# A change to a kernel

A Trainium2 kernel in raw Bass. Each change is traced through the code before it is run; then its result is given, and at the end why.

## The inputs

From the reference program:

~~~python
kernel_name = 'mk_vit_tower_d1_tok_img256_r4_a4190f'
~~~

The reference program's inputs, by name, type and shape:

~~~text
x: float32 [128, 64, 64, 3]
L0_tok_fc0_w: float32 [3, 32]
L0_tok_fc0_b: float32 [32]
L0_tok_ln0_g: float32 [32]
L0_tok_ln0_b: float32 [32]
L0_tok_w1r: float32 [4, 32, 32, 12, 12]
L0_tok_w1i: float32 [4, 32, 32, 12, 12]
L0_tok_w2r: float32 [4, 32, 32, 12, 12]
L0_tok_w2i: float32 [4, 32, 32, 12, 12]
L0_tok_conv_w: float32 [4, 32, 32]
L0_tok_conv_b: float32 [4, 32]
L0_tok_ln_g: float32 [4, 32]
L0_tok_ln_b: float32 [4, 32]
L0_tok_fc1_w: float32 [32, 128]
L0_tok_fc1_b: float32 [128]
L0_tok_fc2_w: float32 [128, 64]
L0_tok_fc2_b: float32 [64]
L0_tok_fc3_w: float32 [64, 1]
L0_tok_fc3_b: float32 [1]
L0_attn_ln_gamma: float32 [64]
L0_attn_ln_beta: float32 [64]
L0_attn_Wq: float32 [64, 64]
L0_attn_bq: float32 [64]
L0_attn_Wk: float32 [64, 64]
L0_attn_bk: float32 [64]
L0_attn_Wv: float32 [64, 64]
L0_attn_bv: float32 [64]
L0_attn_Wpos: float32 [64, 64]
L0_attn_bpos: float32 [64]
L0_attn_Wo: float32 [64, 64]
L0_attn_bo: float32 [64]
L0_attn_u_bias: float32 [1, 4, 1, 16]
L0_attn_v_bias: float32 [1, 4, 1, 16]
L0_ffn_attention_mask: float32 [8, 1, 1, 1024]
L0_ffn_wr: float32 [64, 1]
L0_ffn_br: float32 [1]
L0_ffn_w1: float32 [64, 256]
L0_ffn_b1: float32 [256]
L0_ffn_w2: float32 [256, 64]
L0_ffn_b2: float32 [64]
~~~

## The kernel

This version passes the check below. Parts that the changes do not touch are left out, as marked.

~~~python
from contextlib import ExitStack
import numpy as np
import concourse.bass as bass
from concourse import mybir
F32 = mybir.dt.float32
BF16 = mybir.dt.bfloat16
ALU = mybir.AluOpType
ACT = mybir.ActivationFunctionType
AX_X = mybir.AxisListType.X
P = 128
NIMG = 128
S = 64
PIX = S * S
C = 32
IG = P // C
G = 4
BI = G * IG
LAYERS = 4
M1 = M2 = 12
MODES = M1 * M2
HR = 4
Q = 4
# ... lines 23 to 27 left out
CH = 512
NCH = PIX // CH
# ... lines 30 to 32 left out
def wait_alone(engine, semaphore, value, passed):
    engine.wait_ge(semaphore, value)
    engine.sem_inc(passed, 1)
def wide(psum, j):
    return psum[:, NF * j:NF * j + 2 * NF]
def constants():
# ... lines 39 to 62 left out
    idft_y = np.zeros((4, M2, 2, 4, S), f8)
# ... lines 64 to 87 left out
def tokenizer(nc, ctx, a, tokens, batches):
    def sb(name, shape, dt=F32):
        return ctx.enter_context(nc.sbuf_tensor(name, shape, dt))
    def sem(name):
        return ctx.enter_context(nc.semaphore(name))
    bank = [ctx.enter_context(nc.psum_tensor(f"bank{i}", [P, 2, CH], F32)) for i in range(4)]
    def bk(n):
        return bank[n // 2][:, n % 2, :]
# ... lines 96 to 98 left out
    ym = sb("ym", [P, 2, C, MODES // Q])
    th = sb("th", [P, 4, CH])
    ya = sb("ya", [P, M2, S, 2])
    xa = sb("xa", [P, M2, P])
    xg = sb("xg", [P, HR, M1, M2])
    yg = sb("yg", [P, 2, Q * HR * M1 // Q, M2])
# ... lines 105 to 107 left out
    zt = sb("zt", [96, S // 4, P])
# ... lines 109 to 120 left out
    idft_x, idft_y = sb("idft_x", [96, 256]), sb("idft_y", [96, 256])
# ... lines 122 to 137 left out
    conv_bd = xa[:, 0:LAYERS, :]
    wi_raw = h[:].rearrange("p g n -> p (g n)")[:, 0:2 * C * MODES].rearrange("p (f n) -> p f n", f=2)
    scr_x = a["scr_x"]
    scr_y = a["scr_y"]
    scr_w = a["scr_w"]
    setup_in, setup_v, setup_mm = sem("setup_in"), sem("setup_v"), sem("setup_mm")
    pe_passed = sem("pe_passed")
    setup_g, eps_set, conv_in = sem("setup_g"), sem("eps_set"), sem("conv_in")
# ... lines 146 to 149 left out
    t2_mm, t2_cp, b_mm, b_cp = sem("t2_mm"), sem("t2_cp"), sem("b_mm"), sem("b_cp")
# ... lines 151 to 154 left out
    ym_out, yg_in = sem("ym_out"), [sem("yg_in0"), sem("yg_in1")]
    yt_mm, yt_cp, d_mm, d_cp = sem("yt_mm"), sem("yt_cp"), sem("d_mm"), sem("d_cp")
# ... lines 157 to 163 left out
    NT, NA, NT2, NB = NCH, 4, 3, 2
    MQ = MODES // Q
    MC = CH // (2 * C)
    NMIX = -(-MQ // MC)
    NMV, NMA = (NMIX + 1) // 2, NMIX // 2
# ... lines 169 to 178 stand in the diff
        for half, n in enumerate(("L0_tok_w1i", "L0_tok_w2i")):
            sp.dma_start(wi_raw[:, half, :], a[n].rearrange("l i o x y -> (l i) (o x y)")).then_inc(wi_in, 16)
        consts = [(ident, "k_ident"), (dft_y, "k_dft_y"), (dft_x, "k_dft_x"), (idft_x, "k_idft_x"),
                  (idft_y, "k_idft_y"), (blk, "k_blk"), (centre, "k_centre"), (ones_v, "k_ones_v"),
# ... lines 183 to 189 left out
        with nc.allow_non_contiguous_dma(reason="a few small weights"):
            for i in range(IG):
                rows = slice(C * i, C * (i + 1))
                sp.dma_start(f1_rep[rows, :], a["L0_tok_fc1_w"]).then_inc(setup_in, 16)
                sp.dma_start(conv_rep[rows, :].rearrange("o (l c) -> o l c", l=LAYERS),
                             a["L0_tok_conv_w"].rearrange("l o c -> o l c")).then_inc(setup_in, 16)
                sp.dma_start(cb_raw[rows, 0:1], col(a["L0_tok_fc0_b"])).then_inc(setup_in, 16)
                sp.dma_start(cb_raw[rows, 1:NORMS], a["L0_tok_conv_b"].rearrange("l c -> c l")).then_inc(setup_in, 16)
                sp.dma_start(gam[rows, 0:1], col(a["L0_tok_ln0_g"])).then_inc(setup_in, 16)
                sp.dma_start(bet[rows, 0:1], col(a["L0_tok_ln0_b"])).then_inc(setup_in, 16)
                sp.dma_start(gam[rows, 1:NORMS], a["L0_tok_ln_g"].rearrange("l c -> c l")).then_inc(setup_in, 16)
                sp.dma_start(bet[rows, 1:NORMS], a["L0_tok_ln_b"].rearrange("l c -> c l")).then_inc(setup_in, 16)
            for n in range(IG * RO):
                sp.dma_start(f0_rep[3 * n:3 * n + 3, :], a["L0_tok_fc0_w"]).then_inc(setup_in, 16)
            for i in range(2):
                rows = slice(HID2 * i, HID2 * (i + 1))
                sp.dma_start(f3_rep[rows, :], a["L0_tok_fc3_w"]).then_inc(setup_in, 16)
                sp.dma_start(b2[rows, :], col(a["L0_tok_fc2_b"])).then_inc(setup_in, 16)
# ... lines 208 to 210 left out
        def load_mix(layer):
            for half, (wr, wi) in enumerate((("L0_tok_w1r", "L0_tok_w1i"), ("L0_tok_w2r", "L0_tok_w2i"))):
                for ri, pair in enumerate(((wr, wi), (wi, wr))):
                    rows = slice(64 * half + 32 * ri, 64 * half + 32 * ri + 32)
                    for ro in range(2):
                        if ri == 1 and ro == 0:
                            w = scr_w[half, layer] if isinstance(layer, int) else (
                                scr_w[half, bass.ds(layer, 1)].rearrange("l i o m -> (l i) o m"))
                        else:
                            w = a[pair[ro]][layer].rearrange("i o x y -> i o (x y)")
                        sp.dma_start(mix_w[rows, ro, :, :], w).then_inc(w_in, 16)
        def layer_dmas(L, it, nxt):
            for g in range(G):
                sp.wait_ge(b_cp, L * (G * NB) + (g + 1) * NB)
                sp.dma_start(scr_x[IG * g:IG * (g + 1)].rearrange("i c m -> (i c) m"),
                             xg[:].rearrange("p a b c -> p (a b c)")).then_inc(xg_out, 16)
                sp.wait_ge(xg_out, L * (G * 16) + (g + 1) * 16)
                for hr in range(HR):
                    sp.dma_start(xm[C * hr:C * (hr + 1), hr // 2, IG * g:IG * (g + 1), :],
                                 scr_x[IG * g:IG * (g + 1), :, MODES * hr:MODES * (hr + 1)]
# ... lines 231 to 246 stand in the diff
            sp.wait_ge(w_neg, half + 1)
            sp.dma_start(scr_w[half].rearrange("l i o m -> (l i) (o m)"), wi_raw[:, half, :]).then_inc(neg_out, 16)
        sp.wait_ge(neg_out, 2 * 16)
        load_mix(0)
        sp.wait_ge(xm_zero, 1)
        with sp.Fori(0, batches) as it:
            for g in range(G):
                sp.dma_start(xin[:, g, :, :], a["x"][bass.ds(it * BI + g * IG, IG)]
                             .rearrange("i x y c -> i (x y c)").rearrange("i (q r) -> q i r", q=P)).then_inc(x_in, 16)
            with sp.Fori(0, LAYERS - 1) as l:
                layer_dmas(it * LAYERS + l, it, l + 1)
            layer_dmas(it * LAYERS + LAYERS - 1, it, 0)
            for g in range(G):
                for u in range(2):
                    sp.wait_ge(m3_cp, it * (G * 2) + g * 2 + u + 1)
                    for i in range(2):
                        sp.dma_start(tokens[it * BI + g * IG + 2 * u + i].rearrange("(b q n) -> q b n", b=2, q=4),
# ... lines 264 to 267 left out
    def _(pe):
        mm = nc.tensor.matmul
        nset = 13 + 8 * IG + IG * RO + 4 + 2
        pe.wait_ge(setup_in, nset * 16)
        pe.wait_ge(setup_v, 5)
        for layer in range(LAYERS):
            mm(bk(0)[:, P * layer:P * (layer + 1)], conv_bd[:, layer, :], centre[:], start=True, stop=True)
        mm(bk(1)[:, 0:NORMS], centre[:], cb_raw, start=True, stop=True).then_inc(setup_mm, 1)
        pe.wait_ge(setup_v, 7)
        def variance(M, g, n):
            pe.wait_ge(sq_done, M * (G * 4) + g * 4 + n + 1)
            for k in (2 * n, 2 * n + 1):
                q = k % 4
                m = mm(bk(2 + k // 4)[32 * q:32 * q + 32, :], ones_v[:], sq[:, n % 2, CH * (k % 2):CH * (k % 2 + 1)],
                       start=True, stop=True)
            m.then_inc(var_mm, 1)
        def spread(M, g, k):
# ... lines 285 to 288 left out
            mm(bk(4 + k % 2), selb[:, k % 4, :], high[:, k // 4, :], start=True, stop=True).then_inc(bc_mm, 1)
        def norm(M, first, front, product, squares_last):
            first(0)
            for g in range(G):
                front(g)
                for c in range(NCH):
                    if c >= 2:
                        pe.wait_ge(y_cp, M * (G * NCH) + g * NCH + c - 1)
                    product(g, c)
                    if not squares_last and c % 2 and c >= 3:
                        variance(M, g, (c - 3) // 2)
                    if g and c >= 4:
                        spread(M, g - 1, 2 * c - 8)
                        spread(M, g - 1, 2 * c - 7)
                if squares_last:
                    for n in range(3):
                        variance(M, g, n)
                if g < G - 1:
# ... lines 307 to 312 stand in the diff
                if g or c >= 2:
                    pe.wait_ge(t_cp, L * (G * NT) + g * NT + c - 1)
                for j in range(4):
                    m = pe.transpose(bk(c % 2)[:, P * j:P * (j + 1)], h[:, g, CH * c + P * j:CH * c + P * (j + 1)],
                                     ident[:])
                m.then_inc(t_mm, 1)
            def along_y(g, c):
# ... lines 320 to 322 left out
                for j in range(4):
                    m = mm(wide(bk(6 + (c // 2) % 2), 4 * (c % 2) + j), th[:, c % 4, P * j:P * (j + 1)], dft_y[:],
# ... lines 325 to 327 left out
            def along_x(g):
# ... lines 329 to 340 left out
                else:
                    pe.wait_ge(b_cp, L * (G * NB) + g * NB)
                for c in range(NB):
                    pe.wait_ge(t2_cp, L * (G * NT2) + g * NT2 + 2 + c)
                    for j in range(6):
                        m = mm(wide(bk(2 + c), j), xa[:, 6 * c + j, :], dft_x[:], start=True, stop=True)
# ... lines 347 to 349 left out
            for g in range(G):
# ... lines 351 to 354 left out
                    if g == 1:
                        spread(M - 1, G - 1, c)
                if g < G - 1:
# ... lines 358 to 368 stand in the diff
                        pe.wait_ge(mix_v, L * NMV + n // 2 + 1)
# ... lines 370 to 376 stand in the diff
            def first(g):
                pe.wait_ge(yr_cp, L * G + g + 1)
                for c in range(NY):
                    for j in range(3):
# ... lines 381 to 388 stand in the diff
                    if c >= 2:
                        pe.wait_ge(d_cp, L * (G * ND) + g * ND + c - 1)
                    elif g and c == 0:
                        pe.wait_ge(y_cp, M * (G * NCH) + g * NCH)
                    for j in range(2):
# ... lines 394 to 401 stand in the diff
                        pe.wait_ge(zt_cp, L * (G * NZ) + g * NZ + c - 1)
                    for j in range(4):
                        k = 4 * c + j
                        m = pe.transpose(bk(6 + c % 2)[0:96, P * j:P * (j + 1)],
# ... lines 406 to 419 stand in the diff
            def first0(g):
                pe.wait_ge(xr_cp, it * G + g + 1)
                for o in range(4):
# ... lines 423 to 425 left out
            def product0(g, c):
                if c == 0:
                    pe.wait_ge(xt_cp, it * G + g + 1)
                for j in range(4):
                    r = 4 * c + j
                    m = mm(bk(c % 2)[:, P * j:P * (j + 1)], f0[:, r % RO, :], xt[:, r // RO, :],
                           start=True, stop=True)
                m.then_inc(y_mm, 1)
            norm(M0, first0, lambda g: None, product0, True)
            with pe.Fori(0, LAYERS) as l:
                layer_body(it * LAYERS + l, it * NORMS + l + 1, conv_l[:])
            for g in range(G):
# ... lines 438 to 442 left out
                for n in range(NM + 2):
                    if n < NM:
# ... lines 445 to 449 left out
                        for i in range(2):
                            m = mm(bk(2 * (n % 2) + i), f1[:, 2 * u + i, :], h[:, g, CH * k:CH * (k + 1)],
# ... lines 452 to 474 left out
    def _(dve):
# ... lines 476 to 489 left out
        v.scalar_tensor_tensor(out=f0_rep, in0=f0_sum.broadcast_to([96, C]), scalar=-1.0 / C, in1=f0_rep,
                               op0=ALU.mult, op1=ALU.add).then_inc(setup_g, 1)
# ... lines 492 to 529 left out
        def norm(M, before, front, copy_out):
            before(0)
            for g in range(G):
                front(g)
                if g:
                    stat_step(M, g - 1, 0)
                    stat_step(M, g - 1, 1)
                for c in range(NCH):
                    dve.wait_ge(y_mm, M * (G * NCH) + g * NCH + c + 1)
                    copy_out(g, c).then_inc(y_cp, 1)
                    if g and c + 2 < NST:
                        stat_step(M, g - 1, c + 2)
                    if c == 3 and g < G - 1:
                        before(g + 1)
                    if g and c >= 4:
                        scale(M, g - 1, 2 * c - 8)
                        scale(M, g - 1, 2 * c - 7)
        def layer_body(L, M, bias):
# ... lines 548 to 550 left out
            for g in range(G):
# ... lines 552 to 564 left out
                for c in range(NB):
                    dve.wait_ge(b_mm, L * (G * NB) + g * NB + c + 1)
                    if g and c == 0:
                        dve.wait_ge(xg_out, L * (G * 16) + g * 16)
                    v.tensor_copy(xg[:, :, :, 6 * c:6 * c + 6].rearrange("p h x y -> p y h x"),
                                  bk(2 + c)[:, 0:288].rearrange("p (y h x) -> p y h x", y=6, h=HR)
                                  ).then_inc(b_cp, 1)
            for c in range(0, NMIX, 2):
# ... lines 573 to 579 stand in the diff
            def front(g):
                for c in range(ND):
                    dve.wait_ge(d_mm, L * (G * ND) + g * ND + c + 1)
# ... lines 583 to 589 stand in the diff
                     h[:, g, :].rearrange("p (q r) -> p r q", r=32)[:, 4 * c:4 * c + 4, :],
                     bk(c % 2).rearrange("p (r q) -> p r q", r=4), cb[:, 0:1], None, ALU.add))
            with dve.Fori(0, LAYERS) as l:
# ... lines 593 to 595 left out
            for g in range(G):
# ... lines 597 to 599 left out
                for u in range(2):
# ... lines 601 to 604 left out
                    v.tensor_scalar(tok, bank[3][:, :, :], b3[:, 0:1], None, ALU.add).then_inc(m3_cp, 1)
            dve.wait_ge(tok_out, it * (G * 2 * 32) + G * 2 * 32)
    @block.scalar
    def _(act):
        s = nc.scalar
        nset = 13 + 8 * IG + IG * RO + 4 + 2
        act.wait_ge(setup_in, nset * 16)
        s.activation(epst[:], ident[:, 0:1], ACT.Copy, bias=EPS, scale=0.0).then_inc(eps_set, 1)
        act.wait_ge(eps_set, 1)
        act.wait_ge(setup_v, 7)
        def copy(dst, src):
            return s.activation(dst, src, ACT.Copy)
        def estimate(M, g):
            act.wait_ge(var_mm, M * (G * 4) + (g + 1) * 4)
            s.activation(rstd[:], bank[1][:, :, :], ACT.Abs_reciprocal_sqrt, bias=epst[:, 0:1]).then_inc(rs_done, 1)
        def final(M, g, n, func, gamma, beta):
            act.wait_ge(z_done, M * (G * NCH) + g * NCH + 4 * n + 4)
            hh = h[:, g, 2048 * n:2048 * (n + 1)]
            s.activation(hh, hh, func, bias=beta, scale=gamma).then_inc(h_done, 1)
        def norm(M, front, rest, func, gamma, beta, squares_last):
            front(0)
            for g in range(G):
                if g:
                    estimate(M, g - 1)
                rest(g)
                for n in range(4):
                    act.wait_ge(y_cp, M * (G * NCH) + g * NCH + (NCH if squares_last else 2 * n + 2))
                    if n >= 2:
                        act.wait_ge(var_mm, M * (G * 4) + g * 4 + n - 1)
                    s.activation(sq[:, n % 2, :], h[:, g, 1024 * n:1024 * (n + 1)], ACT.Square).then_inc(sq_done, 1)
                    if n == 3 and g < G - 1:
                        front(g + 1)
                    if g and n >= 2:
                        final(M, g - 1, n - 2, func, gamma, beta)
        def layer_weights(L, l, M):
# ... lines 640 to 642 left out
            copy(cb_l[:], cb[:, l + 1:l + 2] if isinstance(l, int) else cb[:, bass.ds(l + 1, 1)]).then_inc(conv_in, 1)
        def layer_body(L, l, M, pending, func):
            layer_weights(L, l, M)
            estimate(M - 1, G - 1)
            for g in range(G):
# ... lines 648 to 651 left out
                for c in range(NT2):
                    act.wait_ge(t2_mm, L * (G * NT2) + g * NT2 + c + 1)
                    copy(xa[:, 4 * c:4 * c + 4, :].rearrange("p a b -> p (a b)"), bk(4 + c % 2)).then_inc(t2_cp, 1)
# ... lines 655 to 662 left out
            for c in range(1, NMIX, 2):
                act.wait_ge(mix_mm, L * NMIX + c + 1)
                copy(*mixed(c)).then_inc(mix_a, 1)
            def front(g):
# ... lines 667 to 676 left out
        with act.Fori(0, batches) as it:
            def front0(g):
                act.wait_ge(x_in, it * (G * 16) + G * 16)
                copy(xr[:], xin[:, g, :, :].rearrange("p i (o r) -> p o i r", o=4)).then_inc(xr_cp, 1)
                act.wait_ge(xt_mm, it * G + g + 1)
                copy(xt[:].rearrange("p a b -> p (a b)"), bk(6)[0:96, :]).then_inc(xt_cp, 1)
# ... lines 683 to 690 left out
            for g in range(G):
# ... lines 692 to 694 left out
                for n in range(NM + 1):
# ... lines 696 to 699 left out
                    if n:
                        act.wait_ge(m2_mm, it * (G * NM) + g * NM + n)
                        s.activation(g2[:, (n - 1) % 2, :], bk(4 + (n - 1) % 2), ACT.Gelu, bias=b2[:, 0:1]
                                     ).then_inc(m2_done, 1)
D = 64
HEADS, HD, HP = 4, 16, 32
MAX_REL = 30
TL = 8
ROUNDS = NIMG // (2 * TL)
RT = TL * P
FH = 4 * D
KEPT = S // 2 - 1
def attention_constants():
    f4 = np.float32
    pos = np.arange(2 * MAX_REL + 1, dtype=f4)[:, None]
    div = np.exp(np.arange(0, D, 2, dtype=f4) * f4(-np.log(10000.0) / D)).astype(f4)
    ang = (pos * div).astype(f4)
    enc = np.stack([np.sin(ang), np.cos(ang)], -1).reshape(-1, D)
# ... lines 718 to 720 left out
    before = (np.arange(S)[None, :] < t[:, None])
    out = dict(k_enc=enc_t, k_before=before)
    return {k: np.ascontiguousarray(v, np.float32) for k, v in out.items()}
def attention_and_ffn(nc, ctx, a, tokens, out):
    def sb(name, shape, dt=F32):
        return ctx.enter_context(nc.sbuf_tensor(name, shape, dt))
    def sem(name):
        return ctx.enter_context(nc.semaphore(name))
    bank = [ctx.enter_context(nc.psum_tensor(f"pbank{i}", [P, 2, CH], F32)) for i in range(4)]
    def bk(n):
        return bank[n // 2][:, n % 2, :]
    ident, blk, before = sb("ident2", [P, P]), sb("blk2", [P, IG]), sb("before", [P, S])
    enc_t = sb("enc_t", [D + 1, 2 * S - 1])
    w_p, bias_uv = sb("w_p", [P, 5, D + 1]), sb("bias_uv", [P, 2])
    w_t = sb("w_t", [D + 1, 5, P])
    wo_p, wo_t = sb("wo_p", [D, HEADS, HP]), sb("wo_t", [P, D])
    pos_t, pos_bd = sb("pos_t", [P, 2 * S - 1]), sb("pos_bd", [P, HEADS, 2 * S - 1])
    rows = sb("rows", [P, 5, D])
    br = sb("br", [P, 1])
# ... lines 740 to 746 stand in the diff
    q, k = sb("q", [P, RT]), sb("kk", [P, RT])
    val = sb("val", [S, 2 * TL, P])
    att = sb("att", [P, HEADS, TL, S])
    stat = sb("stat", [P, 2, HEADS, TL])
    att_t = sb("att_t", [S, TL, HEADS, P])
    ctx_t = sb("ctx_t", [P, RT])
    h4, x5 = sb("h4", [P, TL, D]), sb("x5", [P, TL, D])
    w, coef = sb("wgt", [P, TL]), sb("coef", [P, TL])
    above, same = sb("above", [P, TL, S]), sb("same", [P, TL, S])
    hid = sb("hid", [P, 2, 2, CH])
    scr_p = a["scr_p"]
    tok_v = tokens.rearrange("i (t d) -> (i t) d", d=D).rearrange("(n p) d -> p n d", p=P)
    out_v = out.rearrange("i t d -> (i t) d").rearrange("(n p) d -> p n d", p=P)
    pos_v = scr_p.rearrange("i t m -> (i t) m").rearrange("(n p) m -> p n m", p=P)
    s2_in, s2_zero, s2_v, s2_mm = sem("s2_in"), sem("s2_zero"), sem("s2_v"), sem("s2_mm")
    a_in, a_x, a_xt, a_xtc, a_q, a_qc, a_var, a_rs = (sem("a_in"), sem("a_x"), sem("a_xt"), sem("a_xtc"), sem("a_q"),
# ... lines 763 to 771 stand in the diff
    @block.sync
    def _(sp):
        col = lambda v: v.rearrange("(c o) -> c o", o=1)
        for t, n in ((ident, "k_ident"), (blk, "k_blk"), (before, "k_before"), (enc_t, "k_enc")):
            sp.dma_start(t[:], a[n]).then_inc(s2_in, 16)
        sp.wait_ge(s2_zero, 4)
        with nc.allow_non_contiguous_dma(reason="a few small weights"):
            for n, (wn, bn) in enumerate((("Wq", "bq"), ("Wq", "bq"), ("Wk", "bk"), ("Wv", "bv"), ("Wpos", "bpos"))):
                for hd in range(HEADS):
                    dst = slice(HP * hd, HP * hd + HD)
                    src = slice(HD * hd, HD * hd + HD)
                    sp.dma_start(w_p[dst, n, 0:D], a["L0_attn_" + wn][src, :]).then_inc(s2_in, 16)
                    sp.dma_start(w_p[dst, n, D:D + 1], col(a["L0_attn_" + bn])[src, :]).then_inc(s2_in, 16)
# ... lines 785 to 790 left out
            for n, v in enumerate((a["L0_attn_ln_gamma"], a["L0_attn_ln_beta"], a["L0_attn_bo"],
                                   a["L0_ffn_wr"].rearrange("d o -> (d o)"), a["L0_ffn_b2"])):
                sp.dma_start(rows[:, n, :], v.rearrange("(a d) -> a d", a=1).broadcast_to([P, D])).then_inc(s2_in, 16)
            sp.dma_start(br[:], a["L0_ffn_br"].rearrange("(a b) -> a b", a=1).broadcast_to([P, 1])).then_inc(s2_in, 16)
            sp.dma_start(w1[:], a["L0_ffn_w1"]).then_inc(s2_in, 16)
            sp.dma_start(w2[:], a["L0_ffn_w2"].rearrange("(n p) d -> p n d", p=P)).then_inc(s2_in, 16)
            sp.dma_start(fb1[:], a["L0_ffn_b1"].rearrange("(n p) -> p n", p=P)).then_inc(s2_in, 16)
        with sp.Fori(0, ROUNDS) as o:
            sp.dma_start(ht[:], tok_v[:, bass.ds(o * TL, TL), :]).then_inc(a_in, 16)
            wait_alone(sp, a_x, o + 1, sp_passed)
        for n in range(S // TL):
            sp.wait_ge(p_v, 2 * (n + 1))
            sp.wait_ge(p_a, 2 * (n + 1))
# ... lines 804 to 815 stand in the diff
        pe.wait_ge(s2_in, NSET * 16)
        pe.wait_ge(s2_v, 1)
        for n in range(5):
            pe.transpose(bk(n // 4)[0:D + 1, P * (n % 4):P * (n % 4 + 1)], w_p[:, n, :], ident[:])
        pe.transpose(bk(2)[:, 0:D], wo_p[:].rearrange("p a b -> p (a b)"), ident[0:D, 0:D]).then_inc(s2_mm, 1)
        pe.wait_ge(s2_v, 3)
        mm(bk(3)[:, 0:2 * S - 1], w_t[:, 4, :], enc_t[:], start=True, stop=True).then_inc(s2_mm, 1)
        pe.wait_ge(s2_v, 5)
        def transposes(src, done):
            for n in range(TL):
                m = pe.transpose(bk(n // 4)[0:D, P * (n % 4):P * (n % 4 + 1)], src[:, n, :], ident[:])
            m.then_inc(done, 1)
        with pe.Fori(0, ROUNDS) as o:
            wait_alone(pe, a_x, o + 1, pe_passed)
            transposes(xa, a_xt)
            pe.wait_ge(a_xtc, o + 1)
            for n in range(2):
                m = mm(bk(2 + n), w_t[:, 1, :], x_t[:, CH * n:CH * (n + 1)], start=True, stop=True)
            m.then_inc(a_q, 1)
        pe.wait_ge(a_qc, ROUNDS)
        for t in range(S):
# ... lines 837 to 839 left out
            m = mm(bk(c % 8)[:, 256 * (t % 2):256 * (t % 2) + 256], qv[:, :, t], pos_bd[:, :, S - 1 - t:2 * S - 1 - t],
                   start=True, stop=True)
            if t % 2:
                m.then_inc(p_mm, 1)
# ... lines 844 to 852 stand in the diff
            m.then_inc(s["qk_mm"], 1)
            for n in range(2 * TL):
                b = (6, 7, 0, 1)[n // 4]
                m = mm(bk(b)[0:S, P * (n % 4):P * (n % 4 + 1)], x_t[:, S * n:S * (n + 1)], w_t[:, 3, :],
                       start=True, stop=True)
            m.then_inc(s["val_mm"], 1)
            pe.wait_ge(s["q_c"], o + 1)
            pe.wait_ge(s["k_c"], o + 1)
            for n in range(2 * TL):
                for hd in range(HEADS):
                    r = slice(HP * hd, HP * (hd + 1))
                    m = mm(bk(2 + hd)[S * (n % 2):S * (n % 2) + S, S * (n // 2):S * (n // 2) + S],
                           q[r, S * n:S * (n + 1)], k[r, S * n:S * (n + 1)], start=True, stop=True)
            m.then_inc(s["score_mm"], 1)
            pe.wait_ge(s["att_n"], o + 1)
            wait_alone(pe, s["val_c"], o + 1, pe_passed)
            for n in range(TL):
# ... lines 870 to 872 left out
                if n == 3:
                    m.then_inc(s["at_mm0"], 1)
            m.then_inc(s["at_mm1"], 1)
            pe.wait_ge(s["at_c0"], o + 1)
            wait_alone(pe, s["at_c1"], o + 1, pe_passed)
            for n in range(2 * TL):
                for hd in range(HEADS):
                    m = mm(bk(n // 8)[HP * hd:HP * (hd + 1), S * (n % 8):S * (n % 8) + S], val[:, n, HP * hd:HP * (hd + 1)],
# ... lines 881 to 883 left out
            for n in range(TL):
                m = mm(bk(6)[:, D * n:D * (n + 1)], ctx_t[:, P * n:P * (n + 1)], wo_t[:], start=True, stop=True)
            m.then_inc(s["wo_mm"], 1)
            wait_alone(pe, s["x5_ready"], o + 1, pe_passed)
            transposes(x5, s["x5t_mm"])
            pe.wait_ge(s["w_ready"], o + 1)
            for n in range(TL):
                m = pe.transpose(bk(4 + n // 4)[:, P * (n % 4):P * (n % 4 + 1)], w[:, n:n + 1].broadcast_to([P, P]),
                                 ident[:])
            m.then_inc(s["wt_mm"], 1)
# ... lines 894 to 900 stand in the diff
            for n in range(TL):
                for c in range(2):
                    m = mm(bk(7)[:, D * n:D * (n + 1)], hid[:, n // 4, c, P * (n % 4):P * (n % 4 + 1)], w2[:, c, :],
                           start=(c == 0), stop=(c == 1))
            m.then_inc(s["y2_mm"], 1)
    def per_token(v, width=D):
        return v.rearrange("p (n a) -> p n a", a=1).broadcast_to([P, TL, width])
    def per_feature(v):
        return v.rearrange("p (a d) -> p a d", a=1).broadcast_to([P, TL, v.shape[-1]])
    @block.vector
    def _(dve):
# ... lines 912 to 914 left out
        v.memset(x_t[D:D + 1, :], 1.0).then_inc(s2_zero, 1)
        dve.wait_ge(s2_in, NSET * 16)
        v.tensor_tensor(w_p[:, 0:2, D], w_p[:, 0:2, D], bias_uv[:], ALU.add).then_inc(s2_v, 1)
        dve.wait_ge(s2_mm, 1)
        v.tensor_copy(w_t[:, 0:4, :].rearrange("p a b -> p (a b)"), bk(0)[0:D + 1, :])
        v.tensor_copy(w_t[:, 4, :], bk(1)[0:D + 1, 0:P]).then_inc(s2_v, 1)
        v.tensor_copy(wo_t[:], bk(2)[:, 0:D]).then_inc(s2_v, 1)
# ... lines 922 to 935 left out
        def normalise(link, dst, src, var_ready, rs_ready, nth):
            total, var, est, u = (ln_s[:, n, :] for n in range(4))
            link(v.reduce_sum(total, src, AX_X))
            link(v.scalar_tensor_tensor(out=dst, in0=per_token(total), scalar=-1.0 / D, in1=src, op0=ALU.mult,
                                        op1=ALU.add))
            link(v.tensor_tensor(tmp[:], dst, dst, ALU.mult))
            link(v.reduce_sum(total, tmp[:], AX_X))
            v.tensor_scalar(var, total, 1.0 / D, EPS, ALU.mult, ALU.add).then_inc(var_ready, 1)
            dve.wait_ge(rs_ready, nth)
            link(v.tensor_tensor(u, var, est, ALU.mult))
            link(v.scalar_tensor_tensor(out=u, in0=u, scalar=-0.5, in1=est, op0=ALU.mult, op1=ALU.mult))
            link(v.scalar_tensor_tensor(out=est, in0=u, scalar=1.5, in1=est, op0=ALU.add, op1=ALU.mult))
            return v.tensor_tensor(dst, dst, per_token(est), ALU.mult)
        def inputs(link, var_ready, rs_ready, base, ready):
            link(normalise(link, xa[:], ht[:], var_ready, rs_ready, base + 1))
            link(normalise(link, xa[:], xa[:], var_ready, rs_ready, base + 2))
            link(v.tensor_tensor(xa[:], xa[:], per_feature(rows[:, 0, :]), ALU.mult))
            v.tensor_tensor(xa[:], xa[:], per_feature(rows[:, 1, :]), ALU.add).then_inc(ready, 1)
        STEPS_A = 17
        with dve.Fori(0, ROUNDS) as o:
            link = Chain(s["seq_a"], o, STEPS_A)
            dve.wait_ge(a_in, o * 16 + 16)
            inputs(link, a_var, a_rs, o * 2, a_x)
            dve.wait_ge(a_xt, o + 1)
            assert link.n == STEPS_A
        for c in range(0, S // 2, 2):
            n = c // 4
            if n >= 2 and c % 4 == 0:
                dve.wait_ge(p_out[n % 2], 16 * (n // 2))
# ... lines 965 to 976 stand in the diff
            dve.wait_ge(s["pos_ld"], o * 16 + 16)
            for hd in range(HEADS):
                link(v.tensor_tensor(att[:, hd, :, :], bk(2 + hd).rearrange("p (n t) -> p n t", t=S),
                                     pos_in[:, :, S * hd:S * (hd + 1)], ALU.add))
# ... lines 981 to 983 left out
            def per_row(x):
                return x.rearrange("p (n a) -> p n a", a=1).broadcast_to([P, HEADS * TL, S])
            link(v.tensor_reduce(top, att_v, AX_X, ALU.max))
            v.tensor_tensor(att_v, att_v, per_row(top), ALU.subtract).then_inc(s["shifted"], 1)
            dve.wait_ge(s["exp_c"], o + 1)
            link(v.reduce_sum(total, att_v, AX_X))
            link(v.reciprocal(top, total))
            v.tensor_tensor(att_v, att_v, per_row(top), ALU.mult).then_inc(s["att_n"], 1)
            dve.wait_ge(s["at_mm1"], o + 1)
            v.tensor_copy(att_t[:, 4:6, :, :].rearrange("p a h t -> p (a h t)").rearrange("p (a b) -> p a b", a=2),
# ... lines 994 to 1002 stand in the diff
            v.tensor_scalar(w[:], w[:], br[:, 0:1], None, ALU.add).then_inc(s["w_ready"], 1)
            link(v.tensor_tensor(h4[:], h4[:], x5[:], ALU.add))
            dve.wait_ge(s["w_ready"], o + 1)
            dve.wait_ge(s["wt_mm"], o + 1)
            for i in range(2):
                r = slice(S * i, S * (i + 1))
                others = bank[2][r, :, :].rearrange("p a b -> p (a b)").rearrange("p (n c j) -> p n c j", c=2, j=S)[:, :, i, :]
                own = w[r, :].rearrange("p (n a) -> p n a", a=1).broadcast_to([S, TL, S])
                link(v.tensor_tensor(above[r, :, :], others, own, ALU.is_gt))
                link(v.tensor_tensor(same[r, :, :], others, own, ALU.is_equal))
            link(v.tensor_tensor(same[:], same[:], per_feature(before[:]), ALU.mult))
            link(v.tensor_tensor(above[:], above[:], same[:], ALU.add))
            link(v.reduce_sum(coef[:], above[:], AX_X))
            link(v.scalar_tensor_tensor(out=coef[:], in0=coef[:], scalar=KEPT - 0.5, in1=w[:], op0=ALU.is_lt,
                                        op1=ALU.mult))
# ... lines 1018 to 1025 stand in the diff
        f = nc.scalar
        act.wait_ge(s2_v, 5)
        def copy(dst, src):
            return f.activation(dst, src, ACT.Copy)
        def estimate(var_ready, rs_ready, nth):
            act.wait_ge(var_ready, nth)
            f.activation(ln_s[:, 2, :], ln_s[:, 1, :], ACT.Abs_reciprocal_sqrt).then_inc(rs_ready, 1)
        with act.Fori(0, ROUNDS) as o:
# ... lines 1034 to 1040 stand in the diff
        for c in range(1, S // 2, 2):
            n = c // 4
            if n >= 2 and c % 4 == 1:
                act.wait_ge(p_out[n % 2], 16 * (n // 2))
# ... lines 1045 to 1055 stand in the diff
            copy(val[:, 0:8, :].rearrange("p a b -> p (a b)").rearrange("p (a b) -> p a b", a=2), bank[3][0:S, :, :])
            copy(val[:, 8:16, :].rearrange("p a b -> p (a b)").rearrange("p (a b) -> p a b", a=2), bank[0][0:S, :, :]
                 ).then_inc(s["val_c"], 1)
            act.wait_ge(s["shifted"], o + 1)
            av = att[:].rearrange("p h n t -> p (h n t)")
            f.activation(av, av, ACT.Exp, scale=float(HD) ** -0.5).then_inc(s["exp_c"], 1)
            act.wait_ge(s["at_mm0"], o + 1)
            copy(att_t[:, 0:2, :, :].rearrange("p a h t -> p (a h t)").rearrange("p (a b) -> p a b", a=2),
                 bank[3][0:S, :, :])
            copy(att_t[:, 2:4, :, :].rearrange("p a h t -> p (a h t)").rearrange("p (a b) -> p a b", a=2),
# ... lines 1066 to 1074 stand in the diff
                    m = f.activation(hid[:, c, n, :], bk(2 - 2 * c + n), ACT.Gelu_apprx_tanh, bias=fb1[:, n:n + 1])
                m.then_inc(s["hid_c"], 1)
# ... lines 1077 to 1083 stand in the diff
        tokenizer(nc, ctx, a, tokens, NIMG // BI)
    with ExitStack() as ctx:
        attention_and_ffn(nc, ctx, a, tokens, out)
def kernel(**inputs):
# ... lines 1088 to 1091 left out
    given = {n: np.ascontiguousarray(v) for n, v in inputs.items()}
    for name, array in {**given, **constants(), **attention_constants()}.items():
        arrays[f"in_{name}"] = array
        aps[name] = nc.dram_tensor(f"in_{name}", array.shape, mybir.dt.from_np(array.dtype), kind="ExternalInput").ap()
    out = nc.dram_tensor("out_0", (NIMG, S, S), F32, kind="ExternalOutput").ap()
# ... lines 1097 to 1099 left out
~~~

## The check

Each version is built for the chip and then run in the instruction-level simulator with its race detector on. The run must end, and the outputs must be finite and agree with the reference within bounds. A version can fail by a data race, a semaphore race, a deadlock, NaN or inf, wrong values, a read of memory that it has not written, or a refusal by the build. The simulator fills memory that was never written with NaN and refuses most reads of bytes that still belong to an earlier tile. The race detector takes semaphore waits and drains, with what follows from them, as order. Queue order serves between TensorE's matmuls and transposes, except in the row-tile case below; on another engine it does not order a compute instruction's write after an earlier compute instruction's read, whatever the distance. It also counts as data races, when nothing orders them, two engines on one PSUM bank and 32-partition quadrant, reads included; two matmuls from different row tiles of one tiling mode into one bank and quadrant; and two Pool instructions in which different Q7 cores both read or both write the same 16 partitions, the cores being counted from each operand's start partition. A wait on an engine's compute instruction covers its earlier compute instructions. Most reads of SBUF or PSUM bytes last written under another tensor's name are refused, padding included.

## Change 1, to the kernel above

~~~diff
--- before.py
+++ after.py
@@ -169,10 +169,12 @@
     NY, ND, NZ = 2, 3, 4
     NST = 5
     NM = 2 * NCH
+    def product_bank(g, c):
+        return 2 + c if g == 0 and c < 4 else c % 2
     def mixed(c):
         n = min(MC, MQ - c * MC)
         return (ym[:, :, :, c * MC:c * MC + n].rearrange("p r c m -> p m (r c)"),
-                bk(c % 4)[:, 0:2 * C * n].rearrange("p (m n) -> p m n", m=n))
+                bk(c % 2)[:, 0:2 * C * n].rearrange("p (m n) -> p m n", m=n))
     block = ctx.enter_context(nc.Block())
     @block.sync
     def _(sp):
@@ -231,16 +233,16 @@
                                  .rearrange("i c m -> c i m")).then_inc(xm_in, 16)
             sp.wait_ge(mix_v, L * NMV + NMV)
             sp.wait_ge(mix_a, L * NMA + NMA)
-            for q in range(Q):
-                sp.dma_start(scr_y[:, q].rearrange("i f r c m -> f i (r c m)"),
-                             ym[32 * q:32 * (q + 1), :, :, :].rearrange("p r c m -> p (r c m)")).then_inc(ym_out, 16)
-            sp.wait_ge(ym_out, L * (Q * 16) + Q * 16)
+            for ri in range(2):
+                sp.dma_start(scr_y[:, ri].rearrange("n i c m -> n i (c m)"),
+                             ym[:, ri, :, :].rearrange("p c m -> p (c m)")).then_inc(ym_out, 16)
+            sp.wait_ge(ym_out, L * (2 * 16) + 2 * 16)
             for g in range(G):
                 if g >= 2:
                     sp.wait_ge(yr_cp, L * G + g - 1)
-                for i in range(IG):
-                    sp.dma_start(yg[C * i:C * (i + 1), g % 2, :, :].rearrange("p (n x) y -> p n (x y)", x=M1 // Q),
-                                 scr_y[IG * g + i].rearrange("q f r c m -> c (q f r) m")).then_inc(yg_in[g % 2], 16)
+                sp.dma_start(yg[:, g % 2, :, :].rearrange("p (n x) y -> p n (x y)", x=M1 // Q),
+                             scr_y[:, :, IG * g:IG * (g + 1)].rearrange("n r i c m -> (i c) (n r) m")
+                             ).then_inc(yg_in[g % 2], 16)
                 if g == 1:
                     load_mix(nxt)
         for half in range(2):
@@ -307,6 +309,8 @@
                     first(g + 1)
                 variance(M, g, 3)
         def layer_body(L, M, layer_conv):
+            def pointwise(g, c):
+                mm(bk(product_bank(g, c)), layer_conv, h[:, g, CH * c:CH * (c + 1)], start=True, stop=False)
             def turn(g, c):
                 if c == 0:
                     pe.wait_ge(h_done, M * (G * 2) - G * 2 + (g + 1) * 2)
@@ -358,11 +362,15 @@
                     turn(g + 1, 0)
                     turn(g + 1, 1)
                 along_x(g)
+            pe.wait_ge(conv_in, L + 1)
+            pe.wait_ge(b_cp, L * (G * NB) + G * NB)
+            for c in range(4):
+                pointwise(0, c)
             pe.wait_ge(xm_in, L * (G * HR * 16) + G * HR * 16)
             wait_alone(pe, w_in, L * (8 * 16) + 8 * 16, pe_passed)
             for c in range(NMIX):
-                if c >= 4:
-                    n = c - 4
+                if c >= 2:
+                    n = c - 2
                     if n % 2:
                         pe.wait_ge(mix_a, L * NMA + n // 2 + 1)
                     else:
@@ -370,7 +378,7 @@
                 for j in range(min(MC, MQ - c * MC)):
                     for q in range(Q):
                         k = q * MQ + c * MC + j
-                        m = mm(bk(c % 4)[32 * q:32 * (q + 1), 2 * C * j:2 * C * (j + 1)],
+                        m = mm(bk(c % 2)[32 * q:32 * (q + 1), 2 * C * j:2 * C * (j + 1)],
                                xm[:, :, :, k].rearrange("p a b -> p (a b)"),
                                mix_w[:, :, :, k].rearrange("p a b -> p (a b)"), start=True, stop=True)
                 m.then_inc(mix_mm, 1)
@@ -381,8 +389,6 @@
                         m = mm(bk(6 + c)[0:96, P * j:P * (j + 1)],
                                yr[:, 3 * c + j, :, :].rearrange("p a b -> p (a b)"), centre[:], start=True, stop=True)
                     m.then_inc(yt_mm, 1)
-            def pointwise(g, c):
-                mm(bk(c % 2), layer_conv, h[:, g, CH * c:CH * (c + 1)], start=True, stop=False)
             def front(g):
                 for c in range(ND):
                     pe.wait_ge(yt_cp, L * (G * NY) + g * NY + (2 * c + 1) // 3 + 1)
@@ -394,8 +400,9 @@
                         m = mm(bk(c % 2)[:, 256 * j:256 * j + 256], yt[:, 2 * c + j, :], idft_x[:],
                                start=True, stop=True)
                     m.then_inc(d_mm, 1)
-                pe.wait_ge(d_cp, L * (G * ND) + g * ND + 2)
-                pointwise(g, 1)
+                if g:
+                    pe.wait_ge(d_cp, L * (G * ND) + g * ND + 2)
+                    pointwise(g, 1)
                 pe.wait_ge(d_cp, L * (G * ND) + (g + 1) * ND)
                 for c in range(NZ):
                     if c >= 2:
@@ -406,14 +413,13 @@
                                          zx[:, 4 * k:4 * k + 4, :].rearrange("p x r -> p (x r)"), ident[:])
                     m.then_inc(zt_mm, 1)
             def product(g, c):
-                if c != 1:
+                if c != 1 and (g or c >= 4):
                     pointwise(g, c)
                 pe.wait_ge(zt_cp, L * (G * NZ) + g * NZ + c // 2 + 1)
                 for j in range(2):
-                    m = mm(bk(c % 2)[:, 256 * j:256 * j + 256], zt[:, 2 * c + j, :], idft_y[:],
+                    m = mm(bk(product_bank(g, c))[:, 256 * j:256 * j + 256], zt[:, 2 * c + j, :], idft_y[:],
                            start=False, stop=(j == 1))
                 m.then_inc(y_mm, 1)
-            pe.wait_ge(conv_in, L + 1)
             norm(M, first, front, product, False)
         with pe.Fori(0, batches) as it:
             M0 = it * NORMS
@@ -573,7 +579,7 @@
                 dve.wait_ge(mix_mm, L * NMIX + c + 1)
                 v.tensor_copy(*mixed(c)).then_inc(mix_v, 1)
             def before(g):
-                dve.wait_ge(yg_in[g % 2], L * (2 * IG * 16) + (g // 2 + 1) * (IG * 16))
+                dve.wait_ge(yg_in[g % 2], L * 32 + (g // 2 + 1) * 16)
                 if g:
                     dve.wait_ge(yt_mm, L * (G * NY) + g * NY)
                 v.tensor_copy(yr[:], yg[:, g % 2, :, :].rearrange("p n (k y) -> p k n y", y=2)).then_inc(yr_cp, 1)
@@ -583,7 +589,8 @@
                     v.tensor_copy(zx[:, :, 8 * c:8 * c + 8].rearrange("p x (k f) -> p k x f", k=2),
                                   bk(c % 2).rearrange("p (k x f) -> p k x f", k=2, x=S)).then_inc(d_cp, 1)
             dve.wait_ge(conv_in, L + 1)
-            norm(M, before, front, lambda g, c: v.tensor_scalar(h[:, g, CH * c:CH * (c + 1)], bk(c % 2), bias, None, ALU.add))
+            norm(M, before, front, lambda g, c: v.tensor_scalar(
+                h[:, g, CH * c:CH * (c + 1)], bk(product_bank(g, c)), bias, None, ALU.add))
         with dve.Fori(0, batches) as it:
             norm(it * NORMS, lambda g: None, lambda g: None,
                  lambda g, c: v.tensor_scalar(
@@ -740,7 +747,9 @@
     w1, w2, fb1 = sb("w1s", [D, FH]), sb("w2s", [P, 2, D]), sb("fb1", [P, 2])
     ht, xa, tmp = sb("ht", [P, TL, D]), sb("xa2", [P, TL, D]), sb("tmp", [P, TL, D])
     ln_s = sb("ln_s", [P, 4, TL])
+    xn_t = sb("xn_t", [D, NIMG * S])
     x_t = sb("x_t", [D + 1, RT])
+    x5_t = sb("x5_t", [D, RT])
     qv = sb("qv", [P, NIMG, S])
     pos_s = sb("pos_s", [P, 2, TL, HEADS * S])
     pos_in = sb("pos_in", [P, TL, HEADS * S])
@@ -763,9 +772,9 @@
                                                       sem("a_qc"), sem("a_var"), sem("a_rs"))
     pe_passed, sp_passed = sem("pe_passed"), sem("sp_passed")
     p_mm, p_v, p_a, p_out = sem("p_mm"), sem("p_v"), sem("p_a"), [sem("p_out0"), sem("p_out1")]
-    names = ("tok_in pos_ld x_ready xt_mm2 xt_c qk_mm q_c k_c val_mm val_c score_mm shifted exp_c att_n at_mm0 at_mm1 "
+    names = ("tok_in pos_ld xt_c qk_mm q_c k_c val_mm val_c score_mm shifted exp_c att_n at_mm0 at_mm1 "
              "at_c0 at_c1 ctx_mm ctx_c wo_mm x5_ready x5t_mm x5t_c w_ready wt_mm hid_mm hid_c y2_mm res "
-             "out_st seq_a seq_b b_var b_rs h4_ready wt_read y2_read").split()
+             "out_st seq_a seq_b b_var b_rs h4_ready").split()
     s = {n: sem("b_" + n) for n in names}
     block = ctx.enter_context(nc.Block())
     NSET = 4 + 5 * HEADS + 5 * HEADS + 2 * HEADS + 1 + 5 + 1 + 3
@@ -804,12 +813,18 @@
             sp.dma_start(scr_p[:, TL * n:TL * (n + 1), :], pos_s[:, n % 2, :, :]).then_inc(p_out[n % 2], 16)
         for n in range(2):
             sp.wait_ge(p_out[n], 16 * (S // TL // 2))
-        with sp.Fori(0, ROUNDS) as o:
+        sp.dma_start(ht[:], tok_v[:, 0:TL, :]).then_inc(s["tok_in"], 16)
+        sp.dma_start(pos_in[:], pos_v[:, 0:TL, :]).then_inc(s["pos_ld"], 16)
+        with sp.Fori(1, ROUNDS) as o:
+            wait_alone(sp, s["h4_ready"], o, sp_passed)
             sp.dma_start(ht[:], tok_v[:, bass.ds(o * TL, TL), :]).then_inc(s["tok_in"], 16)
+            wait_alone(sp, s["shifted"], o, sp_passed)
             sp.dma_start(pos_in[:], pos_v[:, bass.ds(o * TL, TL), :]).then_inc(s["pos_ld"], 16)
-            sp.wait_ge(s["res"], o + 1)
-            sp.dma_start(out_v[:, bass.ds(o * TL, TL), :], xa[:]).then_inc(s["out_st"], 16)
-            wait_alone(sp, s["out_st"], o * 16 + 16, sp_passed)
+            wait_alone(sp, s["res"], o, sp_passed)
+            sp.dma_start(out_v[:, bass.ds(o * TL - TL, TL), :], xa[:]).then_inc(s["out_st"], 16)
+        sp.wait_ge(s["res"], ROUNDS)
+        sp.dma_start(out_v[:, NIMG * S // P - TL:, :], xa[:]).then_inc(s["out_st"], 16)
+        sp.wait_ge(s["out_st"], ROUNDS * 16 + 1)
     @block.tensor
     def _(pe):
         mm = nc.tensor.matmul
@@ -844,9 +859,8 @@
         pe.wait_ge(p_v, S // 4)
         pe.wait_ge(p_a, S // 4)
         with pe.Fori(0, ROUNDS) as o:
-            wait_alone(pe, s["x_ready"], o + 1, pe_passed)
-            transposes(xa, s["xt_mm2"])
-            pe.wait_ge(s["xt_c"], o + 1)
+            wait_alone(pe, s["h4_ready"], o + 1, pe_passed)
+            wait_alone(pe, s["xt_c"], o + 1, pe_passed)
             for n in range(2):
                 mm(bk(2 + n), w_t[:, 0, :], x_t[:, CH * n:CH * (n + 1)], start=True, stop=True)
                 m = mm(bk(4 + n), w_t[:, 2, :], x_t[:, CH * n:CH * (n + 1)], start=True, stop=True)
@@ -894,7 +908,7 @@
             pe.wait_ge(s["x5t_c"], o + 1)
             for c in range(2):
                 for n in range(2):
-                    m = mm(bk(2 - 2 * c + n), w1[:, P * n:P * (n + 1)], x_t[0:D, CH * c:CH * (c + 1)],
+                    m = mm(bk(2 - 2 * c + n), w1[:, P * n:P * (n + 1)], x5_t[:, CH * c:CH * (c + 1)],
                            start=True, stop=True)
                 m.then_inc(s["hid_mm"], 1)
             pe.wait_ge(s["hid_c"], o * 2 + 2)
@@ -965,12 +979,12 @@
             dve.wait_ge(p_mm, c + 1)
             v.tensor_copy(pos_s[:, n % 2, 2 * (c % 4):2 * (c % 4) + 2, :].rearrange("p a b -> p (a b)"), bk(c % 8)
                           ).then_inc(p_v, 1)
-        STEPS_B = 46
+        dve.sem_inc(s["out_st"], 1)
+        STEPS_B = 28
         with dve.Fori(0, ROUNDS) as o:
             link = Chain(s["seq_b"], o, STEPS_B)
             dve.wait_ge(s["tok_in"], o * 16 + 16)
-            inputs(link, s["b_var"], s["b_rs"], o * 3, s["x_ready"])
-            link(v.tensor_tensor(h4[:], ht[:], per_feature(rows[:, 2, :]), ALU.add))
+            v.tensor_tensor(h4[:], ht[:], per_feature(rows[:, 2, :]), ALU.add).then_inc(s["h4_ready"], 1)
             dve.wait_ge(s["qk_mm"], o + 1)
             v.tensor_copy(k[:].rearrange("p (a b) -> p a b", a=2), bank[2][:, :, :]).then_inc(s["k_c"], 1)
             dve.wait_ge(s["score_mm"], o + 1)
@@ -994,9 +1008,10 @@
                           bank[1][0:S, :, :])
             v.tensor_copy(att_t[:, 6:8, :, :].rearrange("p a h t -> p (a h t)").rearrange("p (a b) -> p a b", a=2),
                           bank[2][0:S, :, :]).then_inc(s["at_c1"], 1)
+            dve.wait_ge(s["h4_ready"], o + 1)
             dve.wait_ge(s["wo_mm"], o + 1)
             link(v.tensor_tensor(h4[:].rearrange("p n d -> p (n d)"), bk(6), h4[:].rearrange("p n d -> p (n d)"), ALU.add))
-            normalise(link, x5[:], h4[:], s["b_var"], s["b_rs"], o * 3 + 3).then_inc(s["x5_ready"], 1)
+            normalise(link, x5[:], h4[:], s["b_var"], s["b_rs"], o + 1).then_inc(s["x5_ready"], 1)
             dve.wait_ge(s["x5_ready"], o + 1)
             link(v.tensor_tensor(tmp[:], x5[:], per_feature(rows[:, 3, :]), ALU.mult))
             link(v.reduce_sum(w[:], tmp[:], AX_X))
@@ -1018,8 +1033,9 @@
             dve.wait_ge(s["y2_mm"], o + 1)
             link(v.tensor_tensor(tmp[:], bk(7).rearrange("p (n d) -> p n d", d=D), per_feature(rows[:, 4, :]), ALU.add))
             link(v.tensor_tensor(tmp[:], tmp[:], per_token(coef[:]), ALU.mult))
+            dve.wait_ge(s["out_st"], o * 16 + 1)
             v.tensor_tensor(xa[:], tmp[:], h4[:], ALU.add).then_inc(s["res"], 1)
-            dve.wait_ge(s["out_st"], o * 16 + 16)
+            dve.wait_ge(s["res"], o + 1)
             assert link.n == STEPS_B
     @block.scalar
     def _(act):
@@ -1034,7 +1050,8 @@
             estimate(a_var, a_rs, o * 2 + 1)
             estimate(a_var, a_rs, o * 2 + 2)
             act.wait_ge(a_xt, o + 1)
-            copy(x_t[0:D, :].rearrange("p (a b) -> p a b", a=2), bank[0][0:D, :, :]).then_inc(a_xtc, 1)
+            copy(x_t[0:D, :].rearrange("p (a b) -> p a b", a=2), bank[0][0:D, :, :])
+            copy(xn_t[:, bass.ds(o * RT, RT)].rearrange("p (a b) -> p a b", a=2), bank[0][0:D, :, :]).then_inc(a_xtc, 1)
             act.wait_ge(a_q, o + 1)
             copy(qv[:, bass.ds(o * 2 * TL, 2 * TL), :].rearrange("p i t -> p (i t)").rearrange("p (a b) -> p a b", a=2),
                  bank[1][:, :, :]).then_inc(a_qc, 1)
@@ -1045,11 +1062,9 @@
             act.wait_ge(p_mm, c + 1)
             copy(pos_s[:, n % 2, 2 * (c % 4):2 * (c % 4) + 2, :].rearrange("p a b -> p (a b)"), bk(c % 8)
                  ).then_inc(p_a, 1)
+        act.wait_ge(a_xtc, ROUNDS)
         with act.Fori(0, ROUNDS) as o:
-            estimate(s["b_var"], s["b_rs"], o * 3 + 1)
-            estimate(s["b_var"], s["b_rs"], o * 3 + 2)
-            act.wait_ge(s["xt_mm2"], o + 1)
-            copy(x_t[0:D, :].rearrange("p (a b) -> p a b", a=2), bank[0][0:D, :, :]).then_inc(s["xt_c"], 1)
+            copy(x_t[0:D, :], xn_t[:, bass.ds(o * RT, RT)]).then_inc(s["xt_c"], 1)
             act.wait_ge(s["qk_mm"], o + 1)
             copy(q[:].rearrange("p (a b) -> p a b", a=2), bank[1][:, :, :]).then_inc(s["q_c"], 1)
             act.wait_ge(s["val_mm"], o + 1)
@@ -1066,9 +1081,9 @@
                  bank[0][0:S, :, :]).then_inc(s["at_c0"], 1)
             act.wait_ge(s["ctx_mm"], o + 1)
             copy(ctx_t[:].rearrange("p (a b) -> p a b", a=2), bank[0][:, :, :]).then_inc(s["ctx_c"], 1)
-            estimate(s["b_var"], s["b_rs"], o * 3 + 3)
+            estimate(s["b_var"], s["b_rs"], o + 1)
             act.wait_ge(s["x5t_mm"], o + 1)
-            copy(x_t[0:D, :].rearrange("p (a b) -> p a b", a=2), bank[0][0:D, :, :]).then_inc(s["x5t_c"], 1)
+            copy(x5_t[:].rearrange("p (a b) -> p a b", a=2), bank[0][0:D, :, :]).then_inc(s["x5t_c"], 1)
             for c in range(2):
                 act.wait_ge(s["hid_mm"], o * 2 + c + 1)
                 for n in range(2):
@@ -1077,7 +1092,7 @@
 def vision_tower(nc, a, out):
     tokens = nc.dram_tensor("tokens", (NIMG, PIX), F32, kind="Internal").ap()
     a["scr_x"] = nc.dram_tensor("scr_x", (BI, C, XM), F32, kind="Internal").ap()
-    a["scr_y"] = nc.dram_tensor("scr_y", (BI, Q, 2, 2, C, MODES // Q), F32, kind="Internal").ap()
+    a["scr_y"] = nc.dram_tensor("scr_y", (2 * Q, 2, BI, C, MODES // Q), F32, kind="Internal").ap()
     a["scr_w"] = nc.dram_tensor("scr_w", (2, LAYERS, C, C, MODES), F32, kind="Internal").ap()
     a["scr_p"] = nc.dram_tensor("scr_p", (NIMG, S, HEADS * S), F32, kind="Internal").ap()
     with ExitStack() as ctx:
~~~

### Trace

1. Hunks in order.
   - `product_bank` is added and `mixed` moves from `bk(c % 4)` to `bk(c % 2)`.
   - `scr_y` becomes (8, 2, 16, 32, 36). It is stored by 2 DMAs per layer on `ym_out` and loaded by one DMA per group on `yg_in[g % 2]`.
   - PE `pointwise` moves up, and group 0's chunks 0..3 are started in banks 2..5 before the mix.
   - The mix waits use distance 2. `front`, `product` and the DVE copy follow `product_bank`.
   - `xn_t` and `x5_t` are added. `x_ready`, `xt_mm2`, `wt_read` and `y2_read` go.
   - SP prefetches `ht` and `pos_in` and delays the output store. `out_st` gains a DVE +1.
   - Phase B drops `inputs`, and STEPS_B goes from 46 to 28.
   - ACT saves `xn_t` in phase A and copies it to `x_t` in phase B.

2. Mix banks. MC = 512/64 = 8, MQ = 36, NMIX = 5, NMV = 3, NMA = 2. Chunks 0, 2, 4 use bank 0 and are read by DVE; chunks 1, 3 use bank 1 and are read by ACT. c=2 waits `mix_v` ≥ 3L+1, c=3 waits `mix_a` ≥ 2L+1, c=4 waits `mix_v` ≥ 3L+2. Each covers the chunk two before it in the same bank. Does anything free bank 1 (chunk 3, formerly bank 3) before `front(0)` writes d chunk 1 there? PE waits `yt_cp`, which comes from `first(0)`, which waits `yr_cp`. That copy waits `yg_in`, and SP issues the load only after `mix_a` ≥ L*NMA+NMA. The chain closes.

3. Scratch layout. Partition p of `ym` was 32q+16f+i. With n = 2q+f it is 16n+i, which matches `scr_y[:, ri]` viewed as [8,16,1152]. The load takes n, r, i, c, m to (i c) (n r) m. The strides merge: i = 1152 = 32*36, and n is twice r. That gives [128,16,36] against `yg` viewed as 16 runs of 36. Old order (q f r) equals new (n r). The store pairs a 2-D source with a 3-D destination, as the removed [32,2304] against [2,16,2304] did; element order agrees.

4. Their counts. `ym_out` gains 32 per layer and the wait is 32(L+1), the full sum of both DMAs. `yg_in[0]` takes g=0 and g=2, 32 per layer; `before(2)` waits 32L+32. Can g=2's increments fill g=0's wait? SP issues g=2 after `yr_cp` ≥ 4L+1, which follows that wait. The next layer's `scr_y` and `yg` writes follow `mix_v` of that layer, later on DVE than all `yg_in` waits. Closed.

5. Early pointwise, writes. Banks 2 and 3 last held along_x output; `pe.wait_ge(b_cp, L * (G * NB) + G * NB)` covers the DVE reads. Banks 4 and 5 last held t2; along_x(3) waits `t2_cp` for all three copies of group 3. `conv_l` is covered by `conv_in` ≥ L+1. `layer_weights` runs first in the ACT layer body, and its lines 640 to 642 are left out; the need for `conv_in` only moves to an earlier PE point. `h[:, 0]` is complete through the `h_done` wait in `turn`, and DVE overwrites it only after `y_mm`.

6. Do the open sums survive until `product(0,c)`? Between them PE writes banks 0, 1 (mix, d) and 6, 7 (yt, zt). No start touches banks 2..5, so their written-bits stay set and `start=False` adds. In the group-0 loop, c=3 runs `variance(0,0)`, which starts in bank 2. It waits `sq_done`, whose Square waited `y_cp` ≥ base+2, so y chunk 0 has left bank 2. At c=5 variance 1 is again in bank 2. At c=7 variance 2 goes to bank 3, after `y_cp` ≥ 6. Clean.

7. Remaining chunks of group 0: c=4 uses bank 0 after all d copies; c=5 uses bank 1; c=6 waits `y_cp` ≥ 5, so chunk 4 is out; c=7 waits ≥ 6, so chunk 5 is out. For g=1, `front` waits `y_cp` ≥ 8, then `pointwise(1,1)` waits two d copies. The first spread to banks 4, 5 is at g=1, c=4, after those waits. The DVE lambda uses the same `product_bank`.

8. Space in attention, bytes per partition: constants and weights up to `fb1` 11296; `ht, xa, tmp, ln_s` 6272; `xn_t` 8192*4 = 32768; `x_t` and `x5_t` 8192; `qv` 32768; `pos_s` 16384; `pos_in` 8192; `q, k` 8192; `val` 8192; `att` and `stat` 8448; `att_t` 16384; `ctx_t` 4096; the rest 4096+64+4096+8192. The total is 177632, well below about 208 KiB.

9. `xn_t`. In phase A both ACT copies read bank 0, and `a_xtc` sits on the second, so PE's wait covers both. Eight rounds of 1024 columns fill [64, 8192] before `act.wait_ge(a_xtc, ROUNDS)`. The stored value is the same twice-normalised, scaled token block that phase B recomputed. Row D of `x_t` keeps its memset 1.0.

10. `x_t` reuse. ACT writes round o+1 after its round-o wait on `val_mm`, the last PE read of `x_t`, because the hidden layer now reads `x5_t`. For round 0, ACT waited `a_q` in the last phase-A round. `x5_t` is written before `x5t_c`, which PE awaits, and it is rewritten only after `hid_mm` of the prior round.

11. Does losing `x_ready` expose a bank? PE's new `h4_ready` ≥ o+1 is on a DVE instruction after the prior round's reads of banks 4, 5 (`others`), 6 and 7, so it covers them. Banks 2, 3, 0, 1 were read by ACT for `hid`, and PE waited `hid_c`. Round 0 follows `p_v` and `p_a`.

12. DVE hazards. The h4 write in round o+1 follows the last h4 read through `dve.wait_ge(s["res"], o + 1)`, which also covers `tmp`. The unlinked h4 write is awaited by `h4_ready` before its in-place add. normalise has 7 links; `inputs` has 2*8+1 = 17, matching STEPS_A. 46-17-1 = 28. `b_var` and `b_rs` now rise once a round and are awaited at o+1.

13. SP pipeline. ROUNDS = 8. The `ht` and `pos_in` loads for round 0 follow the last `a_x` and both `p_out` waits. At o=1, `h4_ready` ≥ 1 frees `ht`, `shifted` ≥ 1 frees `pos_in`, and `res` ≥ 1 allows the store of block 0. At o=7 block 6 is stored; the tail stores columns 56..63. DVE round 1 needs tok_in 32, pos_ld 32 and then out_st 17, all issued in SP iteration 1 in that order, so there is no cycle. DVE cannot raise `h4_ready`, `shifted` or `res` further before SP has passed each wait.

14. `out_st` mixes `dve.sem_inc(s["out_st"], 1)` with DMA increments. The Trainium skill's DMA page advises a dedicated semaphore that is 0 at first DMA use. Can the wait for 1 in round 0 be met by a DMA? The first store needs `res` ≥ 1, which comes after that wait, so only DVE's own +1 meets it. Later waits 17, 33, ... and the final 129 each need the full 16 of every store so far, and one store is in flight at a time. The +1 precedes the first store through that wait and `res`. The arithmetic and order hold; whether the builder enforces the advice is not shown.

15. Removed names: no printed line uses `wt_read` or `y2_read`.

16. Weighing: no unordered pair, wrong index or cycle was found. The riskiest new accesses are the open sums in banks 2..5, closed by the `b_cp` and `t2_cp` waits and by the Square's `y_cp` wait, and the mixed use of `out_st`. The forecast is a pass, with a small doubt left for `out_st` and the unseen lines.

Verdict before the run: it passes the check (chance of passing: 84 in 100).

### Result

The version passed the check.

## Why change 1 passed

A near version failed with a data race:

~~~text
PsumBankConflict: PSUM bank conflict (core 0): PE WRITE(pbank2) and the earlier DVE READ(pbank2) both use PSUM bank 4, partitions 0-31, and nothing orders them: the earlier instruction is DVE instruction #5542 and engine PE is only synchronized with DVE instructions through #5539.
Prior Instruction I-6383 : DVE TensorTensor wait:S[b_seq_b]>=R[DVE_tmp_6380] out=[dt.float32@same_set:[[512, 64], [1, 512]]] in=[dt.float32@pbank2_set:[[1024, 64], [128, 8], [1, 64]], dt.float32@wgt_set:[[8, 64], [1, 8], [0, 64]]] op=AluOpType.is_equal  update:S[b_seq_b]++1
[cut]
~~~

From that version to this one:

~~~diff
--- before.py
+++ after.py
@@ -825,5 +825,5 @@
         sp.wait_ge(s["res"], ROUNDS)
         sp.dma_start(out_v[:, NIMG * S // P - TL:, :], xa[:]).then_inc(s["out_st"], 16)
-        sp.wait_ge(s["out_st"], ROUNDS * 16)
+        sp.wait_ge(s["out_st"], ROUNDS * 16 + 1)
     @block.tensor
     def _(pe):
@@ -860,4 +860,5 @@
         pe.wait_ge(p_a, S // 4)
         with pe.Fori(0, ROUNDS) as o:
+            wait_alone(pe, s["h4_ready"], o + 1, pe_passed)
             wait_alone(pe, s["xt_c"], o + 1, pe_passed)
             for n in range(2):
@@ -979,4 +980,5 @@
             v.tensor_copy(pos_s[:, n % 2, 2 * (c % 4):2 * (c % 4) + 2, :].rearrange("p a b -> p (a b)"), bk(c % 8)
                           ).then_inc(p_v, 1)
+        dve.sem_inc(s["out_st"], 1)
         STEPS_B = 28
         with dve.Fori(0, ROUNDS) as o:
@@ -1032,6 +1034,7 @@
             link(v.tensor_tensor(tmp[:], bk(7).rearrange("p (n d) -> p n d", d=D), per_feature(rows[:, 4, :]), ALU.add))
             link(v.tensor_tensor(tmp[:], tmp[:], per_token(coef[:]), ALU.mult))
+            dve.wait_ge(s["out_st"], o * 16 + 1)
             v.tensor_tensor(xa[:], tmp[:], h4[:], ALU.add).then_inc(s["res"], 1)
-            dve.wait_ge(s["out_st"], o * 16 + 16)
+            dve.wait_ge(s["res"], o + 1)
             assert link.n == STEPS_B
     @block.scalar
~~~

The easiest place to break was the start of a phase-B round on PE. The change removes `wait_alone(pe, s["x_ready"], o + 1, pe_passed)`, which made PE wait on DVE before the new round's matmuls. The remaining `s["xt_c"]` wait is now raised by ACT's `copy(x_t[0:D, :], xn_t[...])`, which does not follow DVE's comparisons of the previous round.

Meanwhile `m = mm(bk(4 + n), w_t[:, 2, :], ...)` overwrites banks 4 and 5, from which DVE's previous round reads `others`. The new `wait_alone(pe, s["h4_ready"], o + 1, pe_passed)` keeps them apart. In round o+1, `h4_ready` is raised by a DVE compute instruction after all of round o's comparisons, and by the check's rule a wait on an engine's compute instruction covers its earlier compute instructions.

The near version lacks that line. Its message names a PE write to bank 4 and the earlier DVE `is_equal` read, #5542, with PE synchronized only through #5539. Counting back from the `same` comparison at i = 0, #5539 is likely the instruction that raises `w_ready`, PE's last DVE wait in the round. The PE instruction is not printed; the `bk(4 + n)` matmul is the likely one.

The tokenizer's early sums also hold: PE waits for `b_cp` and `t2_cp` before opening banks 2 to 5, and the variance matmuls wait for `sq_done`, which follows `y_cp`.

The trace in hindsight. The forecast was right. Step 11 decided it: it asked whether losing `x_ready` exposes a bank and closed it with `h4_ready`, the line whose absence broke the near version. Step 16 nevertheless ranked the open sums and `out_st` as riskier. Recounting gives the same 177632 bytes, 28 links and final `out_st` of 129. Step 5 rested partly on left-out lines 640 to 642. Step 14's doubt is settled for this build and simulator only: a DVE +1 before the first DMA was accepted. The Trainium skill's DMA page says the semaphore must be 0 at first DMA use, and the chip's behaviour with it at 1 is not run.

To carry over. When a stage is removed and its semaphore wait goes with it, list every PSUM bank the consumer writes next, and find for each a remaining wait that covers the last read of that bank, such as one on the reader's compute instruction that makes that read or on a later compute instruction of the reader.
